# A change to a kernel

A Trainium2 kernel in raw Bass. Each change is traced through the code before it is run; then its result is given, and at the end why.

## The inputs

From the reference program:

~~~python
kernel_name = 'mk_sandwich_d2_jaxref_r8_ec12b3'
~~~

The reference program's inputs, by name, type and shape:

~~~text
L0_attn_x: float32 [4, 512, 256]
L0_attn_rms_w: float32 [256]
L0_attn_wq: float32 [256, 256]
L0_attn_bq: float32 [256]
L0_attn_wk: float32 [256, 256]
L0_attn_bk: float32 [256]
L0_attn_wv: float32 [256, 256]
L0_attn_bv: float32 [256]
L0_attn_wo: float32 [256, 256]
L0_attn_bo: float32 [256]
L0_ffn_Wg: float32 [256, 8]
L0_ffn_w1: float32 [8, 256, 1024]
L0_ffn_w2: float32 [8, 1024, 256]
L1_attn_W_qkv: float32 [768, 256]
L1_attn_W_proj: float32 [256, 256]
L1_ffn_gate_w: float32 [8, 256]
L1_ffn_w_gate: float32 [8, 128, 256]
L1_ffn_w_up: float32 [8, 128, 256]
L1_ffn_w_down: float32 [8, 256, 128]
L1_ffn_sh_gate: float32 [256, 256]
L1_ffn_sh_up: float32 [256, 256]
L1_ffn_sh_down: float32 [256, 256]
L1_ffn_se_gate_w: float32 [1, 256]
~~~

## The kernel

This version passes the check below. Parts that the changes do not touch are left out, as marked.

~~~python
from contextlib import ExitStack
import numpy as np
import concourse.bass as bass
from concourse import mybir
F32 = mybir.dt.float32
BF16 = mybir.dt.bfloat16
F32R = mybir.dt.float32r
I32 = mybir.dt.int32
U32 = mybir.dt.uint32
ALU = mybir.AluOpType
ACT = mybir.ActivationFunctionType
AX_X = mybir.AxisListType.X
# ... lines 13 to 21 left out
HPG = HEADS // GROUPS
# ... lines 23 to 39 left out
class Joining:
    def __init__(self, nc, ctx, keep, tag, then_stats=True, shift=None):
        self.nc, self.keep, self.then_stats, self.shift = nc, keep, then_stats, shift
        sb = lambda n, shape: ctx.enter_context(nc.sbuf_tensor(f"{tag}_{n}", shape, F32))
        sem = lambda n: ctx.enter_context(nc.semaphore(f"{tag}_{n}"))
        self.stats, self.moments = sb("stats", [P, TPB, 6]), sb("moments", [P, 2, TPB, 2])
        self.var_eps, self.inv = sb("var_eps", [P, 2, TPB]), sb("inv", [P, TPB])
        self.norm_chain, self.var_ready, self.root_ready, self.joined = (
            sem("norm_chain"), sem("var_ready"), sem("root_ready"), sem("joined"))
        self.gate, self.minus_half = keep["gate"], keep["minus_half"]
        self.OFFSET = 2 if shift is not None else 0
        self.CHAIN = (7 if then_stats else 4) + self.OFFSET
        self.offset = sb("offset", [P, TPB])
        self.VARS = 2 if then_stats else 1
    def stats_of(self, src, n0, i):
        ins = self.nc.vector.bn_stats(self.stats[:, i, :],
                                      src[:, bass.ds(n0 + i, 1), :].rearrange("p a d -> p (a d)"))
        if i == TPB - 1:
            ins.then_inc(self.norm_chain, 1)
    def variance(self, dve, which, k, c):
        nc = self.nc
        held(dve, self.gate, self.norm_chain, k * self.CHAIN + c)
        for i in range(TPB):
            last = nc.vector.bn_aggr(self.moments[:, which, i, :], self.stats[:, i, :])
        last.then_inc(self.norm_chain, 1)
        dve.wait_ge(self.norm_chain, k * self.CHAIN + (c + 1))
        nc.vector.tensor_scalar(self.var_eps[:, which, :], self.moments[:, which, :, 1], EPS, None,
                                ALU.add).then_inc(self.var_ready, 1)
    def sub_variance(self, dve, k):
        self.variance(dve, 0, k, 1)
    def normalise_tile(self, dve, k, n0, i):
        sub = self.keep["sub"]
        tile = sub[:, bass.ds(n0 + i, 1), :].rearrange("p a d -> p (a d)")
        if i == 0:
            dve.wait_ge(self.root_ready, k * self.VARS + 1)
        if i == 0 and self.shift is not None:
            self.nc.vector.tensor_tensor(self.offset[:, :], self.moments[:, 0, :, 0], self.inv[:, :],
                                         ALU.mult).then_inc(self.norm_chain, 1)
            dve.wait_ge(self.norm_chain, k * self.CHAIN + 3)
            self.nc.vector.tensor_tensor(self.offset[:, :], self.offset[:, :], self.shift[:, n0:n0 + TPB],
                                         ALU.add).then_inc(self.norm_chain, 1)
            dve.wait_ge(self.norm_chain, k * self.CHAIN + 4)
        if self.shift is not None:
            ins = self.nc.vector.tensor_scalar(tile, tile, self.inv[:, i:i + 1], self.offset[:, i:i + 1],
                                               ALU.mult, ALU.subtract)
        else:
            ins = self.nc.vector.tensor_scalar(tile, tile, self.moments[:, 0, i, 0:1], self.inv[:, i:i + 1],
                                               ALU.subtract, ALU.mult)
        if i == TPB - 1:
            ins.then_inc(self.norm_chain, 1)
    def add(self, dve, k, n0):
        x, sub = self.keep["x"], self.keep["sub"]
        dve.wait_ge(self.norm_chain, k * self.CHAIN + 3 + self.OFFSET)
        self.nc.vector.tensor_tensor(x[:, bass.ds(n0, TPB), :], x[:, bass.ds(n0, TPB), :],
                                     sub[:, bass.ds(n0, TPB), :], ALU.add).then_inc(self.norm_chain, 1)
        dve.wait_ge(self.norm_chain, k * self.CHAIN + 4 + self.OFFSET)
        dve.sem_inc(self.joined, 1)
    def x_variance(self, dve, k, n0):
        self.variance(dve, 1, k, 5)
        self.nc.vector.tensor_copy(self.keep["mean"][:, bass.ds(n0, TPB)],
                                   self.moments[:, 1, :, 0]).then_inc(self.norm_chain, 1)
    def all_on_vector(self, dve, k, n0):
        for i in range(TPB):
            self.stats_of(self.keep["sub"], n0, i)
        self.sub_variance(dve, k)
        for i in range(TPB):
            self.normalise_tile(dve, k, n0, i)
        self.add(dve, k, n0)
        if self.then_stats:
            for i in range(TPB):
                self.stats_of(self.keep["x"], n0, i)
            self.x_variance(dve, k, n0)
    def sub_root(self, pool, gate, k):
        held(pool, gate, self.var_ready, k * self.VARS + 1)
        self.nc.gpsimd.tensor_tensor(self.inv[:, :], self.var_eps[:, 0, :],
                                     self.minus_half[:, :].to_broadcast([P, TPB]), ALU.pow)\
            .then_inc(self.root_ready, 1)
    def x_root(self, pool, gate, k, n0):
        held(pool, gate, self.var_ready, k * 2 + 2)
        self.nc.gpsimd.tensor_tensor(self.keep["rstd"][:, bass.ds(n0, TPB)], self.var_eps[:, 1, :],
                                     self.minus_half[:, :].to_broadcast([P, TPB]), ALU.pow)\
# ... lines 121 to 127 stand in the diff
SECOND = {"v": [P, KC, D], "bias_v": [P, KC], "bias_o": [P, D], "o": [P, KC, D], "g": [P, KC, E0]}
DEEP = 2 * TPB
LATE = 11
LEAD = 96
TAIL = LEAD + 2 * HPG
def stack_buffers(sb, rope):
    q_tiles = HPG * (32 if rope else 64) // P
    return {"q_st": [sb(f"q_st{i}", [P, q_tiles, SEQ], F32R) for i in range(STACKS)],
            "k_st": [sb(f"k_st{i}", [P, HPG, SEQ], F32R) for i in range(STACKS)],
            "v": sb("v", [P, 2, TPB, HEADS, VW]), "nm": sb("nm", [P, TPB, TAIL], F32R)}
def need(eng, sem, count):
    if count > 0:
        eng.wait_ge(sem, count)
def max_work(k):
    if k < 4:
        return [(k, 3, 0)]
    if k < 8:
        return [(k - 4, 2, 0)]
    if k < 10:
        return [(2 * (k - 8), 1, 0), (2 * (k - 8) + 1, 1, 2 * P)]
    return [(h, 0, h * P) for h in range(HPG)]
def prob_work(k):
    if k < 4:
        return [(k, 0, 0)]
    if k < 8:
        return [(k - 4, 1, 0), (k - 4, 3, 3 * P)]
    return [(2 * (k - 8), 2, 0), (2 * (k - 8) + 1, 2, 2 * P)]
def prob_at(T, s):
    t, k = (T - 1, s - LAG) if s >= LAG else (T - 2, s - LAG + MAXES)
    return (t, k) if 0 <= t < STEPS and k < PROBS else None
def project_order(rope):
    return (0, 1, 2, 3) if rope else (0, 2, 1, 3)
PARTS = {"pr": 2, "v": 2, "out": 2, "lg": TPB}
def misc_plan(rope):
    start, done = {}, {}
    def put(name, T, s, done_T, done_s):
        start[name], done[name] = (T, s), (done_T, done_s)
    def early(name, T):
        put(name, T, 3, T, 5)
    def middle(name, T):
        put(name, T, 6, T, 8)
    def late(name, T):
        put(name, T, 10, T + 1, 1 if rope else 0)
    for t in range(STEPS):
        put(("nm", t, 0), t + 1, 2 if rope else 1, t + 1, 3 if rope else 2)
        put(("otr", t, 0), t + 2, 8, t + 2, 9)
    for b in range(1, BATCH):
        T = (b - 1) * GROUPS
        if b == 1:
            put(("yt", b, 0), T, 8, T, 9)
            put(("yt", b, 1), T, 9, T, 10)
        else:
            early(("yt", b, 0), T)
            middle(("yt", b, 1), T)
        pr = project_order(rope)
        late(("pr", b, pr[0]), T)
        early(("pr", b, pr[1]), T + 1)
        middle(("pr", b, pr[2]), T + 1)
        late(("pr", b, pr[3]), T + 1)
        middle(("v", b, 0), T + 3)
        late(("v", b, 1), T + 3)
    for b in range(BATCH - 1):
        T = (b + 1) * GROUPS
        early(("ot", b, 0), T + 2)
        middle(("ot", b, 1), T + 2)
        late(("out", b, 0), T + 2)
        early(("out", b, 1), T + 3)
    last = BATCH - 1
    first = [("yt", 0, 0), ("yt", 0, 1)] + [("pr", 0, j) for j in project_order(rope)]
    values = [("v", 0, 0), ("v", 0, 1)]
    first = first + values if rope else first[:4] + values + first[4:]
    final = [("ot", last, 0), ("ot", last, 1), ("out", last, 0), ("out", last, 1)]
    if rope:
        early(("gc", 0, 0), 3)
        early(("rt", 0, 0), 12)
        middle(("rt", 0, 1), 12)
        put(("lg", 0, 0), 12, 10, 13, 3)
        put(("rt", 1, 0), 13, 5, 13, 7)
        put(("rt", 1, 1), 13, 7, 13, 9)
        put(("lg", 1, 0), 13, 10, 14, 3)
        put(("ot", 2, 0), 14, 4, 14, 6)
        put(("rk", 0, 0), 14, 9, 15, 0)
        put(("rk", 1, 0), 16, 8, 17, 0)
        put(("rt", 2, 0), 16, 4, 16, 6)
        put(("rt", 2, 1), 16, 5, 16, 7)
        put(("lg", 2, 0), 16, 9, 17, 3)
        put(("rk", 2, 0), 17, 6, 17, 8)
        final = final + [("rt", last, 0), ("rt", last, 1), ("lg", last, 0), ("rk", last, 0)]
    order = first + sorted(start, key=lambda name: start[name]) + final
    fills_at, done_at = {}, {}
    for name in sorted(start, key=lambda name: start[name]):
        T, at = start[name]
        for part in range(PARTS.get(name[0], 1)):
            fills_at.setdefault((T + (at + part) // MAXES, (at + part) % MAXES), []).append((name, part))
        done_at.setdefault(done[name], []).append(name)
    return {name: (n % M_BANKS, n // M_BANKS) for n, name in enumerate(order)}, first, final, fills_at, done_at
def attention_phase(nc, keep, w, layer, route, w1=None, w2=None, early=None, stacks=None, wide=None, first=None):
    wide = wide or []
    rope = layer == 0
    scale = 2 * float(HD) ** -0.5 if rope else float(D) ** -0.5
    DIMS = HD // 2 if rope else HD
    PER_TILE = LEAD // (3 * DIMS)
    Q_TILES = HPG // PER_TILE
    TILE_HEADS = P // DIMS
    PT = 2 * HEADS // TILE_HEADS
    x, sub, mean, rstd, rin = keep["x"], keep["sub"], keep["mean"], keep["rstd"], keep["rin"]
    ident, identb, mask_q, minus_half = keep["ident"], keep["identb"], keep["mask_q"], keep["minus_half"]
    ORDER = project_order(rope)
    SHARED = TILE_HEADS // HPG
    FILL, FIRST, FINAL, FILLS_AT, DONE_AT = misc_plan(rope)
    held_sems = []
    with ExitStack() as ctx:
        def sb(name, shape, dt=F32):
            return ctx.enter_context(nc.sbuf_tensor(f"a{layer}_{name}", shape, dt))
        def psum(name, shape, dt=F32):
            return ctx.enter_context(nc.psum_tensor(f"a{layer}_{name}", shape, dt))
        def sem(name):
            held_sems.append(nc.alloc_semaphore(name=f"a{layer}_{name}"))
            return held_sems[-1]
        if not rope:
            w_qk = sb("w_qk", [P, KC, 4, P])
            w_v, w_o = sb("w_v", [P, KC, D]), sb("w_o", [P, KC, D])
        identr = sb("identr", [P, P], F32R)
        if rope:
            w_qk, w_v, w_o, w_g, rms_w = early["qk"], early["v"], early["o"], early["g"], early["rms_w"]
            bias, bias_v, bias_o, rot = early["bias"], early["bias_v"], early["bias_o"], (early["rot1"], early["rot2"])
            part = [sb("part_q", [P, 2, SEQ]), sb("part_k", [P, 2, SEQ])]
            resid = [sb(f"resid{i}", [P, TPB, D]) for i in range(2)]
            w_gc, ones_f = sb("w_gc", [P, KC, E0]), sb("ones_f", [P, P])
        y_t = sb("y_t", [P, KC, SEQ])
        hi, lo = [[sb(f"{n}{i}", [P, SEQ], F32R) for i in range(2)] for n in ("hi", "lo")]
        stacks = stacks or stack_buffers(sb, rope)
        q_st, k_st, v, nm = stacks["q_st"], stacks["k_st"], stacks["v"], stacks["nm"]
        probs = sb("probs", [P, PROBS, SEQ])
        nmax = sb("nmax", [P, 2, TPB, HPG])
        pv_sb = sb("pv_sb", [P, SEQ])
        mask_f, masked_s = sb("mask_f", [P, SEQ]), [sb(f"masked_s{i}", [P, SEQ]) for i in range(2)]
        rsum = sb("rsum", [P, TPB, HPG])
        o_t = sb("o_t", [P, KC, SEQ])
        stats, moments = sb("stats", [P, TPB, 6]), sb("moments", [P, 2, TPB, 2])
        var_eps, inv = sb("var_eps", [P, 2, TPB]), sb("inv", [P, TPB])
        ps_a = first["banks"][0:A_BANKS] if rope else [psum(f"ps_a{i}", [P, SEQ]) for i in range(A_BANKS)]
        ps_b = [first["banks"][A_BANKS] if rope and i == 0 else psum(f"ps_b{i}", [P, SEQ]) for i in range(B_BANKS)]
        ps_pv = psum("ps_pv", [P, SEQ])
        ps_m = [psum(f"ps_m{i}", [P, SEQ]) for i in range(M_BANKS)]
        weights_in, cleared_rows, ones_in = sem("weights_in"), sem("cleared_rows"), sem("ones_in")
        mask_wide, first_less = sem("mask_wide"), sem("first_less")
        v_zeroed, v_ready, identr_ready = sem("v_zeroed"), sem("v_ready"), sem("identr_ready")
        y_first, y_ready = sem("y_first"), sem("y_ready")
        m_full, m_free = [[sem(f"{n}{i}") for i in range(M_BANKS)] for n in ("m_full", "m_free")]
        rotated, turned, hi_done, pieces = sem("rotated"), sem("turned"), sem("hi_done"), sem("pieces")
        pieces_out = [sem(f"pieces_out{i}") for i in range(2)]
        stacked = [sem(f"stacked{i}") for i in range(STACKS)]
        first_keys = [sem(f"first_keys{h}") for h in range(HPG)]
        a_full, a_free, b_full, exps = sem("a_full"), sem("a_free"), sem("b_full"), sem("exps")
        nm_hi, nm_ready = sem("nm_hi"), sem("nm_ready")
        masked, pv_done, pv_copied, rsum_ready = sem("masked"), sem("pv_done"), sem("pv_copied"), sem("rsum_ready")
        sub_stats, x_stats, sub_moments, x_moments = sem("sub_stats"), sem("x_stats"), sem("sub_moments"), sem("x_moments")
        sub_var, x_var, sub_root, x_root = sem("sub_var"), sem("x_var"), sem("sub_root"), sem("x_root")
        normed, joined = sem("normed"), sem("joined")
        scaled_rows, resid_ready, gate_ones = sem("scaled_rows"), sem("resid_ready"), sem("gate_ones")
        shift = keep["shift"][:, 0 if rope else 1, :]
        wide_in, wide_hi, wide_lo = sem("wide_in"), sem("wide_hi"), sem("wide_lo")
        gates, get_at = route["gates"], route["get_at"]
        if rope:
            n_stats, n_moments = sb("n_stats", [P, TILES, 6]), sb("n_moments", [P, TILES, 2])
            base_root = sem("base_root")
            n_var, n_rms = sb("n_var", [P, TILES]), sb("n_rms", [P, TILES])
            ry_t = sb("ry_t", [P, KC, SEQ])
            logits, ex_in, expd = sb("logits", [P, TILES, E0]), sb("ex_in", [P, TILES, E0 + 2]), sb("expd", [P, TILES, E0 + 2])
            top, top_at, top_atf = sb("top", [P, TILES, 8]), sb("top_at", [P, TILES, 8], U32), sb("top_atf", [P, TILES, 2])
            total, inv_total = sb("total", [P, TILES]), sb("inv_total", [P, TILES])
            numbers = sb("numbers", [P, E0])
            hot, hot_sum = sb("hot", [P, 2, TILES, E0]), sb("hot_sum", [P, TILES, E0], BF16)
            prior = sb("prior", [P, TILES + 1, E0], BF16)
            before, ones = sb("before", [P, P], BF16), sb("ones", [P, P], BF16)
            picked, rank, fits = sb("picked", [P, 2, TILES, E0]), sb("rank", [P, 2, TILES]), sb("fits", [P, 2, TILES])
            slot, far, put_at = sb("slot", [P, 2, TILES]), sb("far", [P, 2, TILES]), first["put_at"]
            slot_both, slot_e0 = sb("slot_both", [P, 2, TPB]), sb("slot_e0", [P, TPB])
            spare = [k[:, :, :].rearrange("p k n -> p (k n)") for k in k_st]
            chip_rows = [[[spare[b][:, (k * TPB + i) * D:(k * TPB + i + 1) * D] for i in range(TPB)] for k in range(2)]
                         for b in range(2)]
# ... lines 310 to 422 left out
        def _(pool):
# ... lines 424 to 541 left out
            for T in range(STEPS + 2):
                b, g = divmod(T, GROUPS)
                for s in range(MAXES):
# ... lines 545 to 603 left out
        def _(act):
# ... lines 605 to 629 left out
            def less_evac(t, n):
                name = ("nm", t, 0)
                filled(act, name)
                nc.scalar.copy(q_st[t % STACKS][LEAD:TAIL, n, :], bank(name)[LEAD:TAIL, :])\
                    .then_inc(free(name) if n == Q_TILES - 1 else first_less, 1)
# ... lines 635 to 669 left out
                        .then_inc(exp_done, 1)
            def rows_upper(i):
                act.wait_ge(ry_ready, 2 * TPB + i + 1)
                nc.scalar.copy(chip_rows[0][0][i], tile(sub, 2 * TPB + i)).then_inc(rows_hi, 1)
            def rows_of_last(i):
                n = (BATCH - 1) * TPB + i
                act.wait_ge(bias_ready, 1)
                nc.scalar.activation(chip_rows[1][0][i], tile(x, n), ACT.Identity, bias=row_bias[:, i:i + 1],
                                     scale=rstd[:, n:n + 1]).then_inc(rows_hi, 1)
                nc.scalar.activation(tile(sub, n), tile(x, n), ACT.Identity, bias=row_bias[:, i:i + 1],
                                     scale=rstd[:, n:n + 1]).then_inc(ry_ready, 1)
            def combine_scale(n):
                act.wait_ge(gathered[n % DEEP], 32 * (n // DEEP + 1))
                nc.scalar.activation(rows2[n % DEEP][:, 0, :], rows2[n % DEEP][:, 0, :], ACT.Identity,
                                     scale=gates[:, 0, n:n + 1]).then_inc(scaled_done, 1)
            def evac(name):
                kind, b, n = name
                if kind == "yt":
                    y_evac(b, n)
                elif kind == "rt":
                    route_evac(b, n)
                elif kind == "pr" and not rope:
                    upper_evac(b, n)
                elif kind == "v":
                    v_evac(b, n)
                elif kind == "ot":
                    o_evac(b, n)
                elif kind == "out" and not rope:
                    out_evac(b, n)
            def level(which, like):
                shape = list(like.shape)
                source = keep["level"][:, which:which + 1]
                for _ in shape[2:]:
                    source = source.unsqueeze(1)
                return source.to_broadcast(shape)
            def clear_stack(i):
                nc.scalar.copy(k_st[i][0:LEAD, :, :],
                               keep["level"][0:LEAD, 0:1].unsqueeze(1).to_broadcast([LEAD, HPG, SEQ])).then_inc(cleared_rows, 1)
                put_ones(i)
            def put_ones(i):
                nc.scalar.copy(k_st[i][LEAD:P, :, :], keep["own"][LEAD:P, :].unsqueeze(2).to_broadcast([P - LEAD, HPG, SEQ]))\
                    .then_inc(ones_in, 1)
            def clear_values(count):
                for b in range(2):
                    for i in range(TPB):
                        nc.scalar.copy(v[:, b, i, :, HD:VW], level(0, v[:, b, i, :, HD:VW])).then_inc(v_zeroed, 1)
                act.wait_ge(v_zeroed, count)
                for b in range(2):
                    last = nc.scalar.copy(v[:, b, :, :, HD:HD + 1].rearrange("p i h c -> p i (h c)"),
                                          level(1, v[:, b, :, :, HD:HD + 1].rearrange("p i h c -> p i (h c)")))
                last.then_inc(v_ready, 1)
            if not rope:
                clear_stack(0)
                nc.scalar.copy(nm[:, :, 0:LEAD], level(0, nm[:, :, 0:LEAD])).then_inc(v_zeroed, 1)
                clear_values(2 * TPB + 1)
                for i in range(1, STACKS):
                    clear_stack(i)
            if rope:
                act.wait_ge(keep["early_in"]["rms_w"], 16)
            for c in range(KC):
                y_evac(0, c)
            if rope:
                put_ones(1)
                clear_stack(2)
                upper(0, 0)
                clear_values(2 * TPB)
                upper(0, 1)
            else:
                for j in ORDER[0:2]:
                    upper_evac(0, j)
            for i in range(2):
                v_evac(0, i)
            if not rope:
                for j in ORDER[2:4]:
                    upper_evac(0, j)
            else:
                act.wait_ge(keep["early_in"]["bias_v"], 16)
            for T in range(STEPS + 2):
                b, g = divmod(T, GROUPS)
                for s in range(MAXES):
                    for name in DONE_AT.get((T, s), ()):
                        if name[0] == "nm":
                            less_evac(T - 1, 0)
                    if Q_TILES == 2 and s == LAG and prob_at(T, s):
                        less_evac(T - 1, 1)
                    if prob_at(T, s):
                        t, k = prob_at(T, s)
                        act.wait_ge(b_full, t * PROBS + k + 1)
                        if k in (0, 4, 8):
                            need(act, pv_done, (t - 1) * 3 + (k // 4 + 1))
                        nc.scalar.activation(probs[:, k, :], ps_b[k % B_BANKS][:, :], ACT.Exp,
                                             scale=scale).then_inc(exps, 1)
                    for name in DONE_AT.get((T, s), ()):
                        if name[0] not in ("nm", "otr"):
                            evac(name)
                    if s == 6 and 0 <= T - 2 < STEPS:
                        act.wait_ge(pv_done, (T - 2) * 3 + 3)
                        if T - 3 >= 0:
                            filled(act, ("otr", T - 3, 0))
                        nc.scalar.copy(pv_sb[:, :], ps_pv[:, :]).then_inc(pv_copied, 1)
                    if not rope and T in (1, 4) and s in (4, 6, 8, 10):
                        combine_scale((T // 4 + 2) * TPB + s // 2 - 2)
                    if rope and (T, s) in ((13, 9), (14, 9)):
                        route_exp(T - 13)
                    if rope and g == 0 and b < BATCH and s in (1, 3, 6, 8):
                        scaled(b, (1, 3, 6, 8).index(s))
                    if rope and (T, s) in ((10, 5), (10, 8), (11, 5), (11, 9)):
                        n = 2 * (T - 10) + s // 8
                        cols = (slice(None), n // 2, slice(n % 2 * SEQ, (n % 2 + 1) * SEQ))
                        act.wait_ge(first_in, 16)
                        nc.scalar.copy(w1["hi"][cols], w1["raw"][cols]).then_inc(first_hi, 1)
                    if rope and b + 1 < BATCH:
                        if g == 1 and s == 8:
                            upper(b + 1, 0)
                        if g == 2 and s == 4:
                            upper(b + 1, 1)
                    if wide and g == 1 and s in (3, 6) and b < BATCH:
                        n = s // 3 - 1
                        act.wait_ge(wide_in, 32 * (b + 1))
                        nc.scalar.copy(wide_cols(wide[n][1], b), wide_raw[n][:, :, :]).then_inc(wide_hi, 1)
            if rope:
                route_exp(2)
                for i in range(TPB):
                    rows_upper(i)
            for c in range(KC):
                o_evac(BATCH - 1, c)
            if rope:
                for c in range(KC):
                    route_evac(BATCH - 1, c)
                for i in range(TPB):
                    rows_of_last(i)
                route_exp(BATCH - 1)
            else:
                for half in range(2):
                    out_evac(BATCH - 1, half)
        @block.tensor
        def _(pe):
            def max_unit(t, k):
                n = t * MAXES + k
                ps = ps_a[n % A_BANKS]
                need(pe, a_free, n - A_BANKS + 1)
                if n < HPG:
                    pe.wait_ge(first_keys[n], 16)
                work = max_work(k)
                i, wd = work[0][1], (work[0][1] + 1) * P
                together = min(len(work), PER_TILE)
                for n in range(0, len(work), together):
                    h, _, at = work[n]
                    last = nc.tensor.matmul(ps[:, at:at + together * wd], q_st[t % STACKS][0:LEAD, h // PER_TILE, i * P:wd],
                                            k_st[t % STACKS][0:LEAD, h:h + together, 0:wd], start=(n == 0), stop=(k < 10),
                                            skip_group_check=True)
                if k == 10:
                    last = nc.tensor.matmul(ps[:, :], identb[:, :], mask_q[:, :].unsqueeze(1).to_broadcast([P, HPG, P]),
                                            start=False, stop=True, skip_group_check=True)
                last.then_inc(a_full, 1)
            def prob_unit(t, k):
                n = t * PROBS + k
                ps = ps_b[n % B_BANKS]
                need(pe, exps, n - B_BANKS + 1)
                if k == 0 and Q_TILES == 2:
                    pe.wait_ge(first_less, t + 1)
                if k == (0, 2)[Q_TILES - 1]:
                    emptied(pe, ("nm", t, 0))
                for h, j, at in prob_work(k):
                    wd = SEQ - j * P
                    last = nc.tensor.matmul(ps[:, at:at + wd], k_st[t % STACKS][0:TAIL, h, j * P:(j + 1) * P],
                                            q_st[t % STACKS][0:TAIL, h // PER_TILE, j * P:SEQ], start=True, stop=True,
                                            skip_group_check=True)
                last.then_inc(b_full, 1)
            def less(t):
# ... lines 840 to 929 left out
            def values_of_old(t):
                if t % GROUPS == 0:
                    emptied(pe, ("v", t // GROUPS, 0))
                    emptied(pe, ("v", t // GROUPS, 1))
                pe.wait_ge(masked, t * 4 + 1)
                need(pe, pv_copied, t)
                pv(t, 0).then_inc(pv_done, 1)
                if not rope and t + 2 < STEPS:
                    max_unit(t + 2, 2)
                if not rope and t + 1 < STEPS:
                    less(t + 1)
                pe.wait_ge(masked, t * 4 + 3)
                pv(t, 1)
                pv(t, 3).then_inc(pv_done, 1)
            def first_of_memory():
                pe.wait_ge(keep["first_rows"], 16)
                for c in range(KC):
                    for t in range(CT):
                        for a, z in ((t * P, min(t * P + P, HALF)), (max(t * P, HALF), t * P + P)):
                            if a < z:
                                half = a // HALF
                                nc.tensor.matmul(first["banks"][2 * c + half][:, a - half * HALF:z - half * HALF],
                                                 w1["rows"][:, t, c * P:(c + 1) * P], ident[:, a - t * P:z - t * P],
                                                 start=(a == half * HALF), stop=False, skip_group_check=True)
            def first_of_chip(b, i):
                for half in range(2):
                    n = (b - 2) * TPB + i
                    pe.wait_ge(hot_e0, 2 * n + half + 1)
                    for c in range(KC):
                        for k, ready in ((0, rows_hi), (1, rows_lo)):
                            pe.wait_ge(ready, n + 1)
                            last = nc.tensor.matmul(first["banks"][2 * c + half][:, 0:HALF],
                                                    chip_rows[b - 2][k][i][:, c * P:(c + 1) * P],
                                                    halves[(2 * n + half) % len(halves)], start=False,
                                                    stop=(n == 2 * TPB - 1 and k == 1), skip_group_check=True)
                last.then_inc(tile_added, 1)
            if not rope:
                pe.wait_ge(weights_in, 16 * 3)
            def fill_whole(name):
                for part in range(PARTS.get(name[0], 1)):
                    fill(name, part)
            if rope:
                turn_identity(nc, ps_b[1], ident, 4)
            else:
                pe.wait_ge(c_root[0], 1)
                turn_identity(nc, ps_b[1], ident, 22)
            for i in range(TPB):
                pe.wait_ge(y_first, i + 1)
                for c in range(KC):
                    last = nc.tensor.transpose(bank(("yt", 0, c))[:, i * P:(i + 1) * P], sub[:, i, c * P:(c + 1) * P],
                                               ident[:, :])
                    if i == TPB - 1:
                        last.then_inc(m_full[FILL["yt", 0, c][0]], 1)
            if rope:
                turn_identity(nc, ps_b[1], ident, 6)
            for name in FIRST[KC:]:
                if rope and name in (("pr", 0, 0), ("v", 0, 0)):
                    pe.wait_ge(keep["early_in"]["qk" if name[0] == "pr" else "v"], 16)
                fill_whole(name)
            if rope:
                for n in ("o", "g"):
                    pe.wait_ge(keep["early_in"][n], 16)
            pe.wait_ge(identr_ready, 1)
            turn_identity(nc, ps_b[1], ident, 30 if rope else 14)
            def late_turns(T, s):
                if rope and T == STEPS and LAG <= s:
                    pe.wait_ge(a_free, STEPS * MAXES)
                    turn_identity(nc, ps_a[0], ident, 2)
            FINAL_TURNS = {("ot", BATCH - 1, 0): 6, ("out", BATCH - 1, 0): 8, ("rt", BATCH - 1, 0): 26, ("lg", BATCH - 1, 0): 6}
            TURNS = {(12, 9): 2, (12, 10): 2, (13, 0): 2, (13, 8): 2, (13, 9): 2, (15, 9): 3, (15, 10): 3}
            for T in range(STEPS + 2):
                for s in range(MAXES):
                    if T < STEPS:
                        if s == 0:
                            if not rope and T < STACKS:
                                pe.wait_ge(ones_in, T + 1)
                            elif rope and T in (1, 2):
                                pe.wait_ge(ones_in, T)
                            pe.wait_ge(stacked[T % STACKS], 16 * HPG * (2 * (T // STACKS + 1) - (T % STACKS == 0)))
                        if rope or s != 2:
                            max_unit(T, s)
                        elif T == 0:
                            turn_identity(nc, ps_b[1], ident, 12)
                    if prob_at(T, s):
                        prob_unit(*prob_at(T, s))
                    late_turns(T, s)
                    if not rope and s == 1:
                        if 0 <= T - 2 < STEPS:
                            values_of_old(T - 2)
                        elif T < STEPS:
                            max_unit(T, 2)
                    for name, half in FILLS_AT.get((T, s), ()):
                        if rope or name[0] != "nm" or T < 2:
                            fill(name, half)
                    if rope and (T, s) in TURNS:
                        pe.wait_ge(pv_copied, T - 1 if s > 6 else T - 2)
                        turn_identity(nc, ps_pv, ident, TURNS[T, s])
                    if rope and s == 2 and 0 <= T - 2 < STEPS:
                        values_of_old(T - 2)
                    if s == 5 and 0 <= T - 2 < STEPS:
                        pe.wait_ge(masked, (T - 2) * 4 + 4)
                        pv(T - 2, 2).then_inc(pv_done, 1)
            for name in FINAL:
                if rope and name in FINAL_TURNS:
                    if name == ("ot", BATCH - 1, 0):
                        pe.wait_ge(exps, STEPS * PROBS)
                    turn_identity(nc, ps_b[1], ident, FINAL_TURNS[name])
                if rope and name == ("rk", BATCH - 1, 0):
                    first_of_memory()
                    first_of_chip(2, 0)
                fill_whole(name)
            if rope:
                for i in range(1, TPB):
                    first_of_chip(2, i)
                for i in range(TPB):
                    first_of_chip(3, i)
        @block.vector
        def _(dve):
            def first_rows():
                for i in range(TPB):
                    nc.vector.tensor_scalar(tile(sub, i), tile(x, i), mean[:, i:i + 1], (rin if rope else rstd)[:, i:i + 1],
                                            ALU.subtract, ALU.mult).then_inc(y_first, 1)
            def small_constants():
                nc.vector.tensor_copy(identr[:, :], ident[:, :]).then_inc(identr_ready, 1)
                nc.vector.memset(mask_f[:, 0:SEQ - P], 0.0).then_inc(mask_wide, 1)
                nc.vector.tensor_copy(mask_f[:, SEQ - P:SEQ], mask_q[:, :]).then_inc(mask_wide, 1)
                dve.wait_ge(mask_wide, 2)
            def rotate(b, j):
                name = ("pr", b, j)
                filled(dve, name)
                if j % 2 == 0:
                    need(dve, pieces, (b - 1) * 2 + j // 2 + 1)
                nc.vector.scalar_tensor_tensor(part[j // 2][:, j % 2, :], bank(name)[:, :], bias[:, j:j + 1],
                                               rot[j % 2][:, :], ALU.add, ALU.mult).then_inc(free(name), 1)
                dve.wait_ge(free(name), FILL[name][1] + 1)
                dve.sem_inc(rotated, 1)
            def turn_first():
                dve.wait_ge(rotated, 4)
                dve.wait_ge(turned, 1)
                nc.vector.tensor_tensor(part[1][:, 0, :], part[1][:, 0, :], part[1][:, 1, :], ALU.add).then_inc(turned, 1)
            def lower_first():
                dve.wait_ge(hi_done, 2)
                dve.wait_ge(pieces, 1)
                nc.vector.tensor_tensor(lo[1][:, :], part[1][:, 0, :], hi[1][:, :].bitcast(F32),
                                        ALU.subtract).then_inc(pieces, 1)
            def lower_evac(b, j):
                name, at = ("pr", b, j), ORDER.index(j)
                dve.wait_ge(hi_done, b * PT + at + 1)
                nc.vector.tensor_tensor(lo[at % 2][:, :], bank(name)[:, :], hi[at % 2][:, :].bitcast(F32),
                                        ALU.subtract).then_inc(free(name), 1)
                dve.wait_ge(free(name), FILL[name][1] + 1)
                dve.sem_inc(pieces, 1)
            def project_evac(b, j):
                if rope:
                    rotate(b, j)
                else:
                    lower_evac(b, j)
            def unit_max(t, k):
                n = t * MAXES + k
                ps = ps_a[n % A_BANKS]
                dve.wait_ge(a_full, n + 1)
                if k < 8:
                    i, h = 3 - k // 4, k % 4
                    wd = (i + 1) * P
                    if n > 1:
                        dve.wait_ge(a_free, n - 1)
                    nc.vector.tensor_tensor_reduce(masked_s[n % 2][:, 0:wd], ps[:, 0:wd], mask_f[:, SEQ - wd:SEQ], -1.0,
                                                   -NEG, ALU.add, ALU.min, nmax[:, t % 2, i, h:h + 1]).then_inc(a_free, 1)
# ... lines 1098 to 1108 left out
            def split_max(t):
                dve.wait_ge(a_free, (t + 1) * MAXES)
# ... lines 1111 to 1359 left out
            for T in range(STEPS + 2):
                b, g = divmod(T, GROUPS)
                for s in range(MAXES):
# ... lines 1363 to 2286 left out
~~~

## The check

Each version is built for the chip and then run in the instruction-level simulator with its race detector on. The run must end, and the outputs must be finite and agree with the reference within bounds. A version can fail by a data race, a semaphore race, a deadlock, NaN or inf, wrong values, a read of memory that it has not written, or a refusal by the build. The simulator fills memory that was never written with NaN and refuses most reads of bytes that still belong to an earlier tile. The race detector takes semaphore waits and drains, with what follows from them, as order. Queue order serves between TensorE's matmuls and transposes, except in the row-tile case below; on another engine it does not order a compute instruction's write after an earlier compute instruction's read, whatever the distance. It also counts as data races, when nothing orders them, two engines on one PSUM bank and 32-partition quadrant, reads included; two matmuls from different row tiles of one tiling mode into one bank and quadrant; and two Pool instructions in which different Q7 cores both read or both write the same 16 partitions, the cores being counted from each operand's start partition. A wait on an engine's compute instruction covers its earlier compute instructions. Most reads of SBUF or PSUM bytes last written under another tensor's name are refused, padding included.

## Change 1, to the kernel above

~~~diff
--- before.py
+++ after.py
@@ -121,7 +121,7 @@
             .then_inc(self.root_ready, 1)
 PASSES = ((0, 0), (0, 1), (1, 0))
 MAXES, PROBS = 11, 10
-LAG = 3
+LAG = 2
 A_BANKS, B_BANKS, M_BANKS = 3, 2, 2
 STACKS = 3
 EARLY = {"qk": [P, KC, 4, P], "rms_w": [P, KC], "bias": [P, 4], "rot1": [P, SEQ], "rot2": [P, SEQ]}
~~~

### Trace

**Step 1. The hunk.** One line changes: `LAG = 3` becomes `LAG = 2`. In the printed code `LAG` is read by `prob_at` (PE and ScalarE loops), by ScalarE's `if Q_TILES == 2 and s == LAG`, and by `late_turns`. The places touched include the `ps_b` banks, `probs`, the `nm` bank of `ps_m`, and the semaphores `b_full`, `exps`, `first_less`, `pv_done` and the `m_full`/`m_free` pairs. No shape or allocation changes.

**Step 2. The new slots of `prob_at`.** The line is `t, k = (T - 1, s - LAG) if s >= LAG else (T - 2, s - LAG + MAXES)`, with `MAXES = 11` and `PROBS = 10`.
- Before: s = 3..10 gave k = 0..7 of T-1; s = 0, 1 gave k = 8, 9 of T-2; s = 2 gave k = 10, refused by `k < PROBS`.
- After: s = 2..10 gives k = 0..8 of T-1; s = 0 gives k = 9 of T-2; s = 1 gives k = 10, refused.

Each pair (t, k) still appears exactly once and in order, so the `b_full` and `exps` counts stay whole. The last, k = 9 of the last step, comes at T = STEPS + 1, s = 0, inside the loop. Coverage is intact; only the place has moved, one slot earlier.

**Step 3. What unit k = 0 requires.** `prob_unit` multiplies rows `0:TAIL` of `q_st`, and rows `LEAD:TAIL` are written by `less_evac` from the `nm` bank. The guards are `if k == 0 and Q_TILES == 2: pe.wait_ge(first_less, t + 1)` and `if k == (0, 2)[Q_TILES - 1]: emptied(pe, ("nm", t, 0))`. The `nm` slots in `misc_plan` are literals: `put(("nm", t, 0), t + 1, 2 if rope else 1, t + 1, 3 if rope else 2)`. They do not follow `LAG`. The question is whether k = 0 at s = 2 still comes after the fill and the evacuation in each layer.

**Step 4. The layer without rope.** `stack_buffers` gives q_tiles = HPG·64 // 128, and `max_work` and `prob_work` handle four heads, so `Q_TILES` is 2. The regular fill stands at s = 1 for T < 2; later ones come from `less(t + 1)` in `values_of_old`, also at s = 1. PE reaches k = 0 at s = 2, after the fill. On ScalarE at s = 2, `less_evac(T - 1, 0)` comes from `DONE_AT`, then `less_evac(T - 1, 1)` under `s == LAG`, and only then the wait on `b_full`. Both evacuations precede the Exp, so this order can advance.

**Step 5. The rope layer on PE.** Here q_tiles = 4·32 // 128 = 1, so k = 0 meets `emptied(pe, ("nm", t, 0))`. For t = 0 the fill is planned at (T, s) = (1, 2), because `fills_at` receives (1 + 2 // 11, 2 % 11). At T = 1, s = 2, PE's order is:
1. `max_unit(1, 2)`.
2. `prob_unit(*prob_at(1, 2))`, that is `prob_unit(0, 0)`, which waits for the `nm` bank to be emptied.
3. `late_turns`, then the `FILLS_AT` loop, which holds `fill(("nm", 0, 0), 0)`.

The wait stands in front of the fill it depends on. Before the change k = 0 came at s = 3, one slot after the fill. The only other printed call that could fill it earlier, `less(t + 1)`, is under `not rope`.

**Step 6. The rope layer on ScalarE.** `less_evac(0, 0)` begins with `filled(act, name)`, and its copy increments `free(name)`, since n = 0 = `Q_TILES - 1`. It stands at (1, 3). At (1, 2), ScalarE already meets `prob_at(1, 2) = (0, 0)` and executes `act.wait_ge(b_full, 0 * PROBS + 0 + 1)`. So ScalarE waits for PE's `prob_unit(0, 0)` before it can reach `less_evac`, while PE waits for that `less_evac` before it can issue `prob_unit(0, 0)`. The bodies of `emptied` and `filled` are left out; their use with `free(name)` and `FILL` shows them waiting on the bank's `m_free` and `m_full`. Even without the PE fill being late, ScalarE's own order would close a cycle.

**Step 7. Could an earlier increment release it?** `m_free` of that bank counts fills by `FILL[name][1]`, and only the evacuation of `nm` 0 supplies its count. Earlier evacuations of the bank supply lower counts. Nothing printed releases PE.

**Step 8. Other places.** `late_turns` now also fires at T = STEPS, s = 2, waiting on `a_free` for max units already issued, which is harmless. The wait `need(act, pv_done, ...)` at k = 8 moves to s = 10, after PE's `values_of_old` at s = 2 and `pv(T - 2, 2)` at s = 5. VectorE's loop is left out, and any use of `LAG` there cannot be judged.

**Step 9. Weighing.** The cycle in the rope layer is certain on every schedule, at the first trip with a probability unit, T = 1, s = 2. Possible ordering faults in unseen lines rank behind it. The forecast is a hang, with PE in `emptied` and ScalarE on `b_full`.

Verdict before the run: it deadlocks (chance of passing: 3 in 100).

### Result

The version deadlocked.

~~~text
DeadlockException: Deadlock detected!
simulate(): machine quiescent with 27 timeline(s) still parked — deadlock:
  core 0 I-1509: parked on SemWait { wait: SyncWait { sync_type: semaphore, id: 141, ant_name: Some("a0_m_free1"), wait_mode: sem_ge_imm, wait_value: Some(6), wait_reg: None }, receive_overhead_ns: 29 }
  core 0 I-219: parked on SemWait { wait: SyncWait { sync_type: semaphore, id: 144, ant_name: Some("a0_hi_done"), wait_mode: sem_ge_imm, wait_value: Some(3), wait_reg: None }, receive_overhead_ns: 0 }
  core 0 I-3593: parked on SemWait { wait: SyncWait { sync_type: semaphore, id: 155, ant_name: Some("a0_a_full"), wait_mode: sem_ge_imm, wait_value: Some(15), wait_reg: None }, receive_overhead_ns: 11 }
  core 0 I-416: parked on SemWait { wait: SyncWait { sync_type: semaphore, id: 142, ant_name: Some("a0_rotated"), wait_mode: sem_ge_imm, wait_value: Some(6), wait_reg: None }, receive_overhead_ns: 35 }
[cut]
~~~

## Trying a fix

Steps 5 and 6 found this. In `misc_plan(True)`, `("nm", 0, 0)` is entry 11: bank 1, index 5, so `a0_m_free1` at 6 is its evacuation. Fill and evacuation must precede unit 0. Keeping the fill's slot behind `max_unit(T, 2)` avoids guessing VectorE's order.

~~~diff
--- before.py
+++ after.py
@@ -170,5 +170,5 @@
         put(name, T, 10, T + 1, 1 if rope else 0)
     for t in range(STEPS):
-        put(("nm", t, 0), t + 1, 2 if rope else 1, t + 1, 3 if rope else 2)
+        put(("nm", t, 0), t + 1, 2 if rope else 1, t + 1, 2)
         put(("otr", t, 0), t + 2, 8, t + 2, 9)
     for b in range(1, BATCH):
@@ -1011,4 +1011,7 @@
                         elif T == 0:
                             turn_identity(nc, ps_b[1], ident, 12)
+                    for name, half in FILLS_AT.get((T, s), ()):
+                        if rope and name[0] == "nm":
+                            fill(name, half)
                     if prob_at(T, s):
                         prob_unit(*prob_at(T, s))
@@ -1020,5 +1023,5 @@
                             max_unit(T, 2)
                     for name, half in FILLS_AT.get((T, s), ()):
-                        if rope or name[0] != "nm" or T < 2:
+                        if name[0] != "nm" or (not rope and T < 2):
                             fill(name, half)
                     if rope and (T, s) in TURNS:
~~~

At s = 2 PE now issues the `nm` fill before unit 0, and ScalarE evacuates it before waiting on `b_full`. Bank order and counts stay, since the start slots do not change. ScalarE then waits for `pv_done` at s = 2, which `values_of_old` supplies in the same slot once `masked` allows it. The remaining risk is left-out VectorE or Pool code tied to `LAG` or to the old slots; a pass is more likely than not. Chance of passing: 74 in 100.

The patched version passed the check.

The run confirms that filling and emptying the `nm` bank ahead of unit 0 ends the deadlock while `LAG` stays 2 in both layers; the patched version was not run on a chip. It cures the fault. In the rope layer PE's unit 0 again waits on a fill issued in its own slot, so the one-slot distance between them is given up. The three hunks were tested only together. Moving the fill to s = 1 is another place, untested.

## Why change 1 failed

The deciding rule is that an engine issues its waits in program order, so a wait that stands ahead of what satisfies it, on its own engine or through another, never ends. It follows from the order of the loops. The lag of 3 protected these lines: PE's unit 0 came one slot after the fill, and on ScalarE it shared slot 3 with `less_evac`, which the loop issues first. A chip would hang too; the Trainium skill's hang-debugging page lists unsatisfiable semaphore waits as a cause.

The trace in hindsight. The forecast was right, and steps 5 and 6 decided it. The bodies of `emptied`, `filled` and `fill` are left out, so steps 5 to 7 inferred their counts; the message's value 6 settles the `m_free` side. The ScalarE wait on `b_full` is not in the printed part of the message, and follows from the code. Step 4, on the layer without rope, leans on the left-out `less`, and step 8's "harmless" leans on the unseen `turn_identity`. The first run stopped in layer 0 before PE reached either. The patched version keeps a lag of 2 in both layers and leaves those places as they were, so its pass bears both out, and shows that no use of `LAG` in left-out lines stands in the way.

To carry over. When a constant that places one unit in a hand-written schedule moves, compare it with literal slots of the fills and evacuations it waits on, for each layer, in the order each engine's loop issues them within a slot.
